# A change to a kernel

A Trainium2 kernel in raw Bass. Each change is traced through the code before it is run; then its result is given, and at the end why.

## The inputs

From the reference program:

~~~python
kernel_name = 'mk_gnn_resnorm_d2_gnn_r8_f4b518'
~~~

The reference program's inputs, by name, type and shape:

~~~text
x: float32 [6250, 160]
src: int32 [100000]
dst: int32 [100000]
edge_attr_10: float32 [100000, 10]
edge_attr_32: float32 [100000, 32]
edge_attr_4: float32 [100000, 4]
node_vec1: float32 [6250, 1]
L0_gnn_W1: float32 [64, 8, 64]
L0_gnn_W2: float32 [32, 8, 64]
L0_gnn_W3: float32 [64, 8, 32]
L0_gnn_W4: float32 [32, 8, 32]
L0_gnn_Wm: float32 [160, 160]
L0_gnn_bm: float32 [160]
L0_gnn_Wu: float32 [320, 160]
L0_gnn_bu: float32 [160]
L1_gnn_W_si0: float32 [64, 64]
L1_gnn_W_si1: float32 [32, 32]
L1_gnn_W_l1_0: float32 [64, 64]
L1_gnn_W_l1_1: float32 [32, 32]
L1_gnn_W_l2_00: float32 [64, 64]
L1_gnn_W_l2_10: float32 [32, 64]
L1_gnn_W_l2_01: float32 [64, 32]
L1_gnn_W_l2_11: float32 [32, 32]
L1_gnn_W_fc1: float32 [10, 100]
L1_gnn_W_fc2: float32 [100, 192]
~~~

## The kernel

This version passes the check below. Parts that the changes do not touch are left out, as marked.

~~~python
import math
from contextlib import ExitStack
import concourse.bass as bass
from concourse import mybir
F32 = mybir.dt.float32
I32 = mybir.dt.int32
BF16 = mybir.dt.bfloat16
ALU = mybir.AluOpType
ACT = mybir.ActivationFunctionType
AX = mybir.AxisListType
P = 128
NODES, EDGES = 6250, 100000
BLOCKS = 50
NODE_ROWS = BLOCKS * P
TILES = 784
PAD_NODE = NODES
CHUNK = 16
CHUNKS = TILES // CHUNK
WINDOW = 4
SPAN = 40
FAST_BLOCKS = -(-NODES // P)
TPB = 5
BLOCK_EDGES = TPB * P
HALF = BLOCK_EDGES // 2
SUB = 32
SUBS = P // SUB
TAIL = CHUNK * P
SMALL_BLOCKS = SUBS * FAST_BLOCKS
# ... lines 29 to 44 left out
K3 = 1.0 / math.sqrt(S * 8) / math.sqrt(2.0)
K4 = 1.0 / math.sqrt(V * 8) / math.sqrt(2.0)
class Chain:
    def __init__(self, eng, sem, base=0):
        self.eng, self.sem, self.base, self.n = eng, sem, base, 0
    def step(self, ins):
        self.n += 1
        return ins.then_inc(self.sem, 1)
    def settle(self):
        self.eng.wait_ge(self.sem, self.base + self.n)
# ... lines 55 to 61 stand in the diff
        for lead, fn in stages:
# ... lines 63 to 76 stand in the diff
def choose(eng, order, fast, slow):
    odd = eng.value_load(order[0:1, 0:1], min_val=0, max_val=1)
    with eng.If(odd == 0):
        fast(eng)
    with eng.Else():
        slow(eng)
class Shared:
    pass
def build_program(nc, t, out):
    ctx = ExitStack()
    with ctx:
# ... lines 88 to 99 left out
        v.placed = dram("placed", (FAST_BLOCKS * SLOTS, RW))
        v.sums1 = [dram(f"sums1_{r}", (TABLE_ROWS, UW)) for r in range(COPIES)]
        v.y_table = dram("y_table", (FAST_BLOCKS * P, D))
        v.block_start = nc.dram_tensor("block_start", (2 * P, 1), I32).ap()
        v.length_parts = nc.dram_tensor("length_parts", (30, TILES * P + TAIL), BF16).ap()
        v.chunk_group = nc.dram_tensor("chunk_group", (CHUNKS + 1, 1), I32).ap()
        v.tile_slot = nc.dram_tensor("tile_slot", (1, TILES + 4), I32).ap()
        v.split_rows = nc.dram_tensor("split_rows", (2, TILES * P), BF16).ap()
        v.tile_base = dram("tile_base", (CHUNKS, CHUNK))
# ... lines 109 to 134 left out
        v.before = sb("before", [P, P])
        v.earlier = sb("earlier", [P, CHUNK, CHUNK])
        v.held = [sb(f"held{k}", [P, FAST_BLOCKS]) for k in range(2)]
# ... lines 138 to 147 left out
        v.block_base = sb("block_base", [P, SMALL_BLOCKS])
# ... lines 149 to 155 left out
def setup_phase(nc, t, v):
    with ExitStack() as local:
# ... lines 158 to 181 left out
        with nc.Block() as block:
            @block.sync
            def _(sp):
                def load(dst, src):
                    n_loads[0] += 1
                    sp.dma_start(dst, src).then_inc(loaded, 16)
                load(v.w1[:], t["w1"])
                load(v.w3[:], t["w3"])
                load(v.w_node0[:], t["w_node0"])
                load(v.w_node1[:], t["w_node1"])
                for i in range(3):
                    load(v.w2[32 * i:32 * i + 32, :], t["w2"])
                    load(v.w4[32 * i:32 * i + 32, :], t["w4"])
                load(v.wm_t[:, 0, :], t["wm_t"][0:P, :])
                load(v.wm_t[0:32, 1, :], t["wm_t"][P:D, :])
                load(v.wu_bot[:, 0, :], t["wu_bot"][0:P, :])
                load(v.wu_bot[0:32, 1, :], t["wu_bot"][P:D, :])
                load(v.wu_s[:], t["wu_top"][0:S, :])
                load(v.wu_v[:], t["wu_top"][S:D, :])
                load(v.bu[:], t["bu"])
                load(v.w_out0[:], t["w_out0"])
                load(v.w_out1[:], t["w_out1"])
                load(v.fc1[:], t["fc1"])
                load(v.fc2[:], t["fc2"])
                load(v.src_int[:], t["src_cols"])
                load(v.dst_int[:], t["dst_cols"])
                load(v.a_col[:], t["a_cols"])
                sp.dma_start(lengths[:], t["e10_t"].rearrange("r e -> (r e)").rearrange("(p q) -> p q", p=P)).then_inc(lengths_in, 16)
                sp.wait_ge(zeroed, 2)
                for j in range(3):
                    for i in range(3):
                        load(fc1_all[32 * j + 10 * i:32 * j + 10 * i + 10, :], t["fc1"])
                load(v.w_post[0:S, 0:64], t["w_out0"][0:S, :])
                load(v.w_post[S:P, 64:96], t["w_out1"][0:S, :])
                for i in range(3):
                    load(v.w_post[32 * i:32 * i + 32, 96 + 32 * i:128 + 32 * i], t["w_out1"][S:96, :])
                load(v.w_post[96:128, 192:256], t["w_out0"][S:96, :])
                load(v.w_post[0:32, 256:320], t["w_out0"][S:96, :])
                load(v.w_post[32:64, 320:384], t["w_out0"][S:96, :])
                sp.wait_ge(zeroed, 3)
                sp.dma_start(v.placed.rearrange("(a s) d -> a s d", s=SLOTS)[:, LEAST:, :].rearrange("a (p r) d -> p a (r d)", p=P),
                             zeros[:].unsqueeze(1).broadcast_to([P, FAST_BLOCKS, TAIL_ROWS * RW // P])).then_inc(cleared, 16)
# ... lines 224 to 229 left out
            def _(pool):
# ... lines 231 to 234 left out
                pool.iota(v.block_base[:], [[SUB, SMALL_BLOCKS]], base=0, channel_multiplier=0, allow_small_or_imprecise_dtypes=True)
# ... lines 236 to 249 left out
            def _(dve):
# ... lines 251 to 297 left out
            def _(pe):
# ... lines 299 to 304 left out
def products_phase(nc, t, v):
    with ExitStack() as local:
# ... lines 307 to 316 left out
        hot = [v.sb(f"r_hot{k}", [P, FAST_BLOCKS, CHUNK], F32, local) for k in range(2)]
        count = [v.sb(f"r_count{k}", [P, FAST_BLOCKS], F32, local) for k in range(2)]
        ties = [v.sb(f"r_ties{k}", [P, CHUNK, CHUNK], F32, local) for k in range(2)]
        tied = [v.sb(f"r_tied{k}", [P, CHUNK], F32, local) for k in range(2)]
        picked = v.sb("r_picked", [P, CHUNK, FAST_BLOCKS], F32, local)
# ... lines 322 to 328 left out
        with nc.Block() as block:
            @block.gpsimd
            def _(pool):
                for k in range(2):
                    pool.memset(g[k][:], 0.0).then_inc(blank, 1)
                with pool.Fori(0, BLOCKS // 2) as i:
                    for k in range(2):
# ... lines 336 to 342 left out
                        chain.step(pool.tensor_tensor(tied[k][:], ties[k][:, :, 0:1].rearrange("p a b -> p (a b)"), ties[k][:, :, 1:2].rearrange("p a b -> p (a b)"), ALU.add))
            @block.sync
            def _(sp):
                sp.wait_ge(blank, 2)
                sp.sem_inc(g_free, 2)
                def load(i, k):
# ... lines 349 to 352 left out
                def store(i, k):
# ... lines 354 to 357 left out
                def landed(i, k):
                    sp.wait_ge(g_out[k], i * 16 + 16)
                    sp.sem_inc(g_free, 1)
                skewed(sp, BLOCKS, 2, (3, load), (1, store), (0, landed))
            @block.tensor
            def _(pe):
                pe.sem_inc(banks_full, 4)
                with pe.Fori(0, BLOCKS // 2) as i:
                    for k in range(2):
# ... lines 367 to 380 left out
                        pe.matmul(bank[7][:, 256:256 + FAST_BLOCKS], v.before[:], count[k][:], start=True, stop=False)
                        pe.matmul(bank[7][:, 256:256 + FAST_BLOCKS], v.ones[:], v.held[k][:], start=False, stop=True).then_inc(banks_full, 1)
# ... lines 383 to 387 left out
            def _(act):
                act.sem_inc(act_done, 2)
                with act.Fori(0, BLOCKS // 2) as i:
# ... lines 391 to 401 left out
            def _(dve):
                dve.sem_inc(dve_done, 2)
                dve.sem_inc(rank_chain, 8)
                with dve.Fori(0, BLOCKS // 2) as i:
                    for k in range(2):
# ... lines 407 to 411 left out
                        dve.tensor_tensor(hot[k][:], own.unsqueeze(1).broadcast_to([P, FAST_BLOCKS, CHUNK]),
                                          v.count_row[:, 0:FAST_BLOCKS].unsqueeze(2).broadcast_to([P, FAST_BLOCKS, CHUNK]), ALU.is_equal).then_inc(hot_ready, 1)
# ... lines 414 to 423 left out
                        dve.tensor_tensor(picked[:], hot[k][:].rearrange("p a t -> p t a"),
                                          bank[7][:, 256:256 + FAST_BLOCKS].unsqueeze(1).broadcast_to([P, CHUNK, FAST_BLOCKS]), ALU.mult).then_inc(dve_done, 1)
                        dve.wait_ge(dve_done, b * 2 + 4)
                        chain.step(dve.tensor_tensor(v.held[1 - k][:], v.held[k][:], count[k][:], ALU.add))
# ... lines 428 to 431 left out
                        chain.step(dve.scalar_tensor_tensor(v.slot[:, at], v.bucket[:, at], float(SLOTS), place[:], ALU.mult, ALU.add))
def windows_phase(nc, t, v):
    with ExitStack() as local:
        grid = v.sb("grid", [CHUNKS, CHUNK, P], I32, local)
        part_int = v.sb("part_int", [CHUNKS, 2, CHUNK * P], I32, local)
        part = v.sb("part", [CHUNKS, 2, CHUNK * P], BF16, local)
        misfit = v.sb("misfit", [FAST_BLOCKS, 4], F32, local)
        held_summed = v.sem("held_summed", local)
        misfit_ready = v.sem("misfit_ready", local)
        next_first = v.sb("next_first", [CHUNKS, 1], I32, local)
        falls = v.sb("falls", [CHUNKS, CHUNK * P], F32, local)
        fall = v.sb("fall", [CHUNKS, 4], F32, local)
# ... lines 444 to 462 left out
        small = v.sb("small", [CHUNKS, 8, CHUNK], F32, local)
        least, most, base, over, rel = (small[:, n, :] for n in range(5))
        ints = v.sb("ints", [CHUNKS, 3, CHUNK], I32, local)
        chunk = v.sb("chunk", [CHUNKS, 4], F32, local)
        chunk_int = v.sb("chunk_int", [CHUNKS, 2], I32, local)
        zero_int = v.sb("zero_int", [1, 1], I32, local)
        odd = v.sb("odd", [CHUNKS, 1], I32, local)
# ... lines 470 to 480 left out
        with nc.Block() as block:
            @block.sync
            def _(sp):
                sp.dma_start(grid[:], t["dst_rows"].rearrange("(c j) e -> c j e", j=CHUNK)).then_inc(grid_in, 16)
                sp.dma_start(next_first[:], t["dst_flat"][CHUNK * P:CHUNK * P * (CHUNKS + 1), :].rearrange("(c e) a -> c (e a)", c=CHUNKS)[:, 0:1], allow_slow_non_contiguous=True).then_inc(grid_in, 16)
                sp.dma_start(tile_last[:], t["dst_cols"][P - 1:P, :].broadcast_to([P, TILES])).then_inc(lasts_in, 16)
                sp.wait_ge(tables_ready, 1)
                sp.dma_start(v.chunk_group[0:CHUNKS, :], chunk_int[:, 0:1]).then_inc(tables_out, 16)
                sp.dma_start(v.chunk_group[CHUNKS:, :], zero_int[:]).then_inc(tables_out, 16)
# ... lines 490 to 494 left out
                for n in range(2):
                    sp.dma_start(v.split_rows[n, :].rearrange("(c e) -> c e", c=CHUNKS), part[:, n, :]).then_inc(tables_out, 16)
# ... lines 497 to 503 left out
            def _(pool):
# ... lines 505 to 512 left out
            def _(dve):
                chain = Chain(dve, chain_sem)
                chain.step(dve.memset(zero_int[:], 0))
                chain.step(dve.memset(zero_slots[:], 0))
                dve.wait_ge(lasts_in, 16)
                dve.wait_ge(iotas, 3)
                for n in range(4):
                    chain.step(dve.tensor_scalar(junk[:, n, :], tile_last[:], bound[:, n:n + 1], None, ALU.is_lt, ALU.add, accum_out=full_tiles[:, n:n + 1]))
# ... lines 521 to 524 left out
                for n, mask in enumerate((-64, 63)):
                    chain.step(dve.tensor_scalar(part_int[:, n, :], nodes, mask, None, ALU.bitwise_and))
# ... lines 527 to 529 left out
                chain.step(dve.tensor_reduce(least, grid[:], AX.X, ALU.min))
                chain.link(dve.tensor_reduce(most, grid[:], AX.X, ALU.max))
# ... lines 532 to 536 left out
                chain.step(dve.tensor_scalar(chunk_int[:, 0:1], chunk[:, 1:2], 0.25, None, ALU.mult))
                chain.link(dve.tensor_scalar(rel, base, chunk[:, 1:2], 0.25, ALU.subtract, ALU.mult))
                chain.step(dve.tensor_scalar(small[:, 5, :], rel, float(SPAN - WINDOW), 0.0, ALU.subtract, ALU.max))
                chain.link(dve.tensor_tensor(over, most, base, ALU.subtract))
                chain.link(dve.tensor_scalar(small[:, 6, :], over, float(4 * WINDOW - 1), 0.0, ALU.subtract, ALU.max))
                chain.link(dve.tensor_tensor(small[:, 7, :], small[:, 5, :], small[:, 6, :], ALU.add))
                chain.step(dve.tensor_reduce(chunk[:, 2:3], small[:, 7, :], AX.X, ALU.add))
# ... lines 544 to 546 left out
                chain.step(dve.tensor_scalar(chunk[:, 3:4], chunk_int[:, 1:2], float(SPAN), None, ALU.mult))
# ... lines 548 to 554 left out
                chain.step(dve.tensor_tensor(falls[:, 0:CHUNK * P - 1], nodes[:, 0:CHUNK * P - 1], nodes[:, 1:], ALU.is_gt))
                chain.link(dve.tensor_tensor(fall[:, 0:1], nodes[:, CHUNK * P - 1:], next_first[:], ALU.is_gt))
                chain.link(dve.tensor_reduce(fall[:, 1:2], falls[:, 0:CHUNK * P - 1], AX.X, ALU.max))
                chain.step(dve.tensor_tensor(fall[:, 2:3], fall[:, 0:1], fall[:, 1:2], ALU.add))
                dve.wait_ge(nodes_in, 64)
                for n in range(4):
                    chain.step(dve.tensor_scalar(junk[:, n, 0:P], edge_nodes[:, n, :], bound[:, n:n + 1], None, ALU.is_lt, ALU.add, accum_out=inside[:, n:n + 1]))
                chain.step(dve.tensor_scalar(full_tiles[:], full_tiles[:], float(TILES - 1), float(P), ALU.min, ALU.mult))
# ... lines 563 to 568 left out
                chain.step(dve.tensor_scalar(misfit[:, 0:1], violations[0:FAST_BLOCKS, 16:17], float(SLOTS), 0.0, ALU.subtract, ALU.max))
                chain.link(dve.tensor_scalar(misfit[:, 1:2], violations[0:FAST_BLOCKS, 16:17], -1.0, float(LEAST), ALU.mult, ALU.add))
# ... lines 571 to 577 left out
            def _(pe):
                pe.wait_ge(counted, 1)
                pe.matmul(violations[0:FAST_BLOCKS, 16:17], v.held[BLOCKS % 2][:], v.ones[:, 0:1], start=True, stop=True).then_inc(held_summed, 1)
                pe.wait_ge(excess_ready, 1)
                pe.wait_ge(misfit_ready, 1)
                pe.matmul(violations[0:1, 0:1], chunk[:, 2:3], v.ones[0:CHUNKS, 0:1], start=True, stop=False)
                pe.matmul(violations[0:1, 0:1], misfit[:, 3:4], v.ones[0:FAST_BLOCKS, 0:1], start=False, stop=True).then_inc(violations_summed, 1)
                for k in range(2):
                    pe.matmul(violations[0:1, 8:9], excess[:, k:k + 1], v.ones[:, 0:1], start=(k == 0), stop=False)
                pe.matmul(violations[0:1, 8:9], fall[:, 2:3], v.ones[0:CHUNKS, 0:1], start=False, stop=True).then_inc(order_summed, 1)
def normalise(dve, act_wait, chain, raw, stats, outs, signal, passed):
# ... lines 589 to 594 left out
    for out_view, in_view in outs:
        chain.step(dve.tensor_scalar(out_view, in_view, stats[:, 6:7], stats[:, 10:11], ALU.subtract, ALU.mult))
    chain.settle()
def layer0(nc, t, v):
    with ExitStack() as local:
        U = COPIES
        N = 4
# ... lines 602 to 606 left out
        placed_rows = [flat[:, ROWS * RW * k:ROWS * RW * (k + 1)].rearrange("p (j d) -> p j d", d=RW) for k in range(N)]
        tables = [flat[:, COPIES * MW * k:COPIES * MW * (k + 1)].rearrange("p (r d) -> p r d", d=MW) for k in range(N)]
# ... lines 609 to 624 left out
        each = lambda name, shape: [v.sb(f"{name}{k}", shape, F32, local) for k in range(N)]
# ... lines 626 to 657 left out
        loads = [v.sem(f"n_loads{k}", local) for k in range(N)]
        blocks_in = [v.sem(f"n_blocks_in{k}", local) for k in range(N)]
        stores = [v.sem(f"n_stores{k}", local) for k in range(N)]
# ... lines 661 to 677 left out
        with nc.Block() as block:
            def nodes_sync(sp, fast):
                sp.sem_inc(stored, N)
                def load_rows(i, k):
                    b = i * N + k
                    if fast:
# ... lines 684 to 689 left out
                def load(i, k):
                    at = bass.ds((i * N + k) * P, P)
                    sp.wait_ge(raw_chain, (i * N + k) * 3 + 1)
                    sp.dma_start(x[k][:], t["x"][at, :]).then_inc(loads[k], 16)
                    sp.dma_start(xs[k][:], t["x_t"][0:S, at]).then_inc(loads[k], 16)
                    sp.dma_start(xv[k][:], t["x_t"][S:D, at]).then_inc(loads[k], 16)
                def store(i, k):
                    sp.wait_ge(outs_ready, i * N + k + 3)
                    sp.dma_start(v.y_table[bass.ds((i * N + k) * P, P), :], y[k][:]).then_inc(stores[k], 16)
# ... lines 699 to 705 stand in the diff
                    if free is not None:
                        sp.wait_ge(expanded, free)
                    half = (c % 2) * SPAN
                    sp.dma_start(windows[:, bass.ds(half, SPAN), :],
                                 v.products.rearrange("(g n) (b c) -> (n b) g c", n=4, b=NB)[:, bass.ds(group, SPAN), :]).then_inc(chunk_landed, 16)
                def load_batch(i, h):
                    sp.wait_ge(built, i * CHUNK + 4 * h + 4)
                    edges = bass.ds(i * (CHUNK * P) + h * (4 * P), 4 * P)
                    sp.dma_start(id_rows[h][:], v.split_rows[:, edges]).then_inc(edges_in[h], 16)
                    for n in range(4):
                        sp.dma_start(features[h][32 * n:32 * n + 32, :, :].rearrange("p a b -> p (a b)"), t["e32_t"][:, edges]).then_inc(edges_in[h], 16)
                load_chunk(0)
                sp.wait_ge(chunk_landed, 16)
# ... lines 719 to 725 stand in the diff
                    for h in range(2):
                        load_batch(c + 1, h)
                    sp.wait_ge(chunk_landed, c * 16 + 32)
                    sp.sem_inc(chunk_ready, 1)
                for h in range(2, 4):
                    load_batch(CHUNKS - 1, h)
                sp.wait_ge(f_done, TILE_RING + TILES)
                sp.sem_inc(agg_full, N)
                nodes_sync(sp, True)
            def slow_sync(sp):
# ... lines 736 to 739 left out
                with sp.Fori(0, TILES // U) as i:
# ... lines 741 to 746 left out
                sp.sem_inc(sums_full, N)
                nodes_sync(sp, False)
            @block.sync
            def _(sp):
                choose(sp, v.scattered_order, fast_sync, slow_sync)
            def fast_gpsimd(pool):
                pool.sem_inc(f_done, TILE_RING)
                def scatter(i, k):
                    if k % TILE_RING == 0:
                        pool.wait_ge(slots_taken, i * 2 + k // TILE_RING + 1)
                    pool.wait_ge(copied, i * CHUNK + k + 5)
                    pool.sem_inc(passed, 1)
                    pool.indirect_dma_start(v.placed[:, :], bass.IndirectOffsetOnAxis(slots_now[k // TILE_RING][:, k % TILE_RING:k % TILE_RING + 1], 0),
                                            message[:, k % TILE_RING, :], None).then_inc(scattered[k % TILE_RING], 16)
# ... lines 761 to 767 stand in the diff
                def gather(i, k):
                    tile = i * U + k
                    pool.wait_ge(messages, tile + 1)
                    pool.wait_ge(idx_ready, tile + 1)
                    pool.sem_inc(passed, 1)
                    pool.indirect_dma_start(rows[k % 2].rearrange("p b d -> p (b d)"), None, v.products[:, :],
                                            bass.IndirectOffsetOnAxis(source_idx[k][:, 0:1], 0)).then_inc(rows_in[k], 16)
                def scatter(i, k):
                    tile = i * U + k
# ... lines 777 to 782 left out
                with pool.Fori(0, TILES // U) as i:
                    for k in range(U):
                        gather(i, k)
                        if k:
                            scatter(i, k - 1)
                    scatter(i, U - 1)
            @block.gpsimd
            def _(pool):
                choose(pool, v.scattered_order, fast_gpsimd, slow_gpsimd)
            def nodes_vector(dve, fast):
                dve.sem_inc(raw_chain, 3 * N)
                dve.sem_inc(outs_ready, 2)
                def select(i, k):
                    b = i * N + k
                    dve.wait_ge(blocks_in[k], i * 16 + 16)
                    dve.wait_ge(agg_full, b + N - 1)
# ... lines 799 to 803 left out
                def measure(i, k):
                    b = i * N + k
                    chain = Chain(dve, raw_chain, b * 3 + 3 * N)
# ... lines 807 to 812 left out
                def norm(i, k):
                    b = i * N + k
# ... lines 815 to 818 left out
                    chain.step(dve.tensor_scalar(xn_parts[k][:, 0:S], raw[k][:, 0:S], mean, scale, ALU.subtract, ALU.mult))
                    chain.step(dve.tensor_scalar(xn_parts[k][:, S:D].rearrange("p (i c) -> p i c", i=3),
# ... lines 821 to 823 left out
                def finish(i, k):
                    b = i * N + k
                    a = v.a_col[:, bass.ds(b, 1)]
                    dve.wait_ge(outs_full, b + 1)
                    dve.wait_ge(stored, b + 1)
                    out = p_out[k % 2]
                    parts = out[:, 128:320].rearrange("p (i w) -> p i w", i=3)
                    dve.tensor_scalar(y[k][:, 0:S], out[:, 0:S], a, None, ALU.mult)
                    dve.tensor_scalar(y[k][:, S:D].rearrange("p (i c) -> p i c", i=3), parts[:, :, 0:V], a, None, ALU.mult)
                    own = v.own[:, bass.ds(b, 1), :].rearrange("p a d -> p (a d)")
                    dve.scalar_tensor_tensor(own[:, 0:S], out[:, S:128], a, xn_parts[k][:, 0:S], ALU.mult, ALU.add)
# ... lines 835 to 841 stand in the diff
                dve.memset(message[:, :, D:MW], 1.0).then_inc(ones_set, 1)
                dve.sem_inc(built, 16)
                def build(i, k):
                    tile, h, q = i * CHUNK + k, k // 4, k % 4
                    if k % TILE_RING == 0:
                        dve.wait_ge(f_done, tile + 1)
                        dve.tensor_copy(slots_now[k // TILE_RING][:], v.slot[:, bass.ds(tile, TILE_RING)]).then_inc(slots_taken, 1)
                    dve.wait_ge(edges_in[h], i * 80 + 80)
                    dve.wait_ge(ids_spread, i * 4 + h + 1)
                    dve.wait_ge(expanded, tile + 13)
                    for j in range(WINDOW):
# ... lines 853 to 859 stand in the diff
                dve.memset(flat[:, 0:17 * MW], 0.0).then_inc(zeroed, 1)
                dve.memset(msg[:, :, D:MW], 1.0).then_inc(ones_set, 1)
                dve.wait_ge(ones_set, 1)
                dve.sem_inc(messages, 2)
                with dve.Fori(0, TILES // U) as i:
                    for k in range(U):
                        tile = i * U + k
                        chain = Chain(dve, prepared, tile * STEPS)
                        dve.wait_ge(scatter_done, tile + 1)
                        dve.tensor_copy(source_idx[k][:], v.dst_int[:, bass.ds(tile, 1)]).then_inc(idx_ready, 1)
# ... lines 870 to 873 left out
                        chain.step(dve.tensor_tensor(target_idx[k][:], dup[:, k:k + 1], v.src_col[:, bass.ds(tile, 1)], ALU.max))
# ... lines 875 to 881 left out
            def _(dve):
                choose(dve, v.scattered_order, fast_vector, slow_vector)
            def nodes_tensor(pe, fast):
                def sum_rows(i, k):
                    b = i * N + k
# ... lines 887 to 891 left out
                def turn_sums(i, k):
                    b = i * N + k
                    pe.wait_ge(loads[k], i * 48 + 48)
                    if fast:
# ... lines 896 to 907 left out
                    pe.wait_ge(raw_chain, b * 3 + 3 * N - 5)
# ... lines 909 to 911 left out
                def update(i, k):
                    pe.wait_ge(sums_turned, i * N + k + 3)
                    pe.matmul(p_h[k % 2], at_a[k][:], v.wmu_a[:], start=False, stop=False)
                    pe.matmul(p_h[k % 2], at_b[k][:], v.wmu_b[:], start=False, stop=True).then_inc(h_full, 1)
                def turn_xn(i, k):
                    b = i * N + k
# ... lines 918 to 920 left out
                    pe.transpose(p_xn[k % 2][0:S, 0, :], xn_parts[k][:, 0:S], v.ident[:])
                    for c in range(3):
                        last = pe.transpose(p_xn[k % 2][0:V, 1 + c, :], xn_parts[k][:, S + 32 * c:S + 32 * c + 32], v.ident[:])
                    last.then_inc(xn_full, 1)
                def outputs(i, k):
                    b = i * N + k
                    pe.wait_ge(xn_turned, b + 3)
                    pe.wait_ge(outs_ready, b + 1)
                    pe.matmul(p_out[k % 2][:, 0:128], xn_s[k][:], v.w_node0[:], start=True, stop=True)
                    for c in range(3):
# ... lines 931 to 937 stand in the diff
                slots = [0] * CHUNK
                def load_slots(i):
                    _, slots[:] = nc.values_load_multi_w_load_instructions(
                        v.tile_slot[:, bass.ds(i * CHUNK + 4, CHUNK)], engines=(mybir.EngineType.PE,), min_val=0, max_val=2 * SPAN - WINDOW)
                def spread_ids(i, k):
                    if k % 4:
                        return
                    h = k // 4
                    pe.wait_ge(edges_in[h], i * 80 + 80)
                    pe.wait_ge(built, i * CHUNK + 4 * h + 12)
                    pe.matmul(p_node[h % 2].rearrange("p a b -> p (a b)"), v.ones2[:], id_rows[h][:], start=True, stop=True).then_inc(ids_spread, 1)
                slots[CHUNK - 1] = pe.value_load(v.tile_slot[:, 3:4], min_val=0, max_val=2 * SPAN - WINDOW)
                pe.sem_inc(expanded, CHUNK)
                def expand(i, k):
                    tile, q = i * CHUNK + k, k % 4
                    slot = slots[(k - 1) % CHUNK]
                    pe.wait_ge(chunk_ready, i + 1)
                    pe.wait_ge(built, tile + 17)
                    pe.wait_ge(copied, tile + 1)
                    for j in range(WINDOW):
# ... lines 958 to 964 stand in the diff
                pe.sem_inc(sums_ready, U)
                with pe.Fori(0, TILES // U) as i:
                    for k in range(U):
                        tile = i * U + k
                        pe.wait_ge(messages, tile + 3)
                        pe.matmul(summed[k][:, 0:MW], same[:, k, :], msg[:, k, :], start=True, stop=True).then_inc(sums_ready, 1)
                pe.wait_ge(totals, TILES)
                nodes_tensor(pe, False)
            @block.tensor
            def _(pe):
                choose(pe, v.scattered_order, fast_tensor, slow_tensor)
            def nodes_scalar(act, fast):
                act.sem_inc(sums_turned, 2)
                act.sem_inc(xn_turned, 2)
                def copy_agg(i, k):
                    act.wait_ge(agg_full, i * N + k + N + 1)
                    act.copy(agg[k][:], p_agg[k % 2]).then_inc(agg_taken, 1)
                def copy_sums(i, k):
                    act.wait_ge(sums_full, i * N + k + (1 if fast else N + 1))
                    act.copy(at_a[k][:], p_turn[k % 2][:, 0, :])
                    act.copy(at_b[k][:], p_turn[k % 2][0:33, 1, :]).then_inc(sums_turned, 1)
                def root(i, k):
                    act.wait_ge(var_ready, i * N + k + 1)
                    act.activation(stats[k][:, 9:10], stats[k][:, 8:9], ACT.Sqrt).then_inc(rooted, 1)
                def copy_xn(i, k):
                    act.wait_ge(xn_full, i * N + k + 1)
# ... lines 991 to 997 stand in the diff
                act.sem_inc(copied, U)
                act.wait_ge(ones_set, 1)
                def copy_messages(i, k):
                    tile, q = i * CHUNK + k, k % 4
                    if q == 0:
                        act.wait_ge(f_done, tile + 4)
# ... lines 1004 to 1010 stand in the diff
                    for k in range(U):
                        tile = i * U + k
                        act.wait_ge(scatter_done, tile + 1)
                        act.wait_ge(sums_ready, tile + 5)
                        act.copy(total[:, k, :], summed[k][:, 0:MW]).then_inc(totals, 1)
                nodes_scalar(act, False)
            @block.scalar
            def _(act):
                choose(act, v.scattered_order, fast_scalar, slow_scalar)
def layer1_edges(nc, t, v):
    with ExitStack() as local:
# ... lines 1022 to 1039 left out
        sums_t = v.sb("sums_t", [P, 3, 4, SUBS, SUB], F32, local)
# ... lines 1041 to 1088 left out
        BODY = SUBS * TPB
        ALL = SMALL_BLOCKS * TPB
        def block_end(fn):
            def at(i, k):
                if k % TPB == TPB - 1:
                    fn(i, k // TPB, i * SUBS + k // TPB)
            return at
        def group_end(fn):
            def at(i, k):
                if k == BODY - 1:
                    fn(i)
            return at
        with nc.Block() as block:
            def fast_sync(sp):
                sp.sem_inc(hid_full, 4)
                sp.sem_inc(weighed, BODY)
                sp.wait_ge(padded, 2)
                def load_block(i, q):
                    b = i * SUBS + q
                    first = sp.value_load(v.block_start[bass.ds(b, 1), :], min_val=0, max_val=TILES * P)
                    edges = bass.ds(first, BLOCK_EDGES)
                    sp.wait_ge(weighed, b * TPB + TPB)
                    sp.sem_inc(passed_sp, 1)
                    sp.dma_start(b_rec[q][:].rearrange("p j a -> p (j a)"), t["records"][edges, :].rearrange("(p j) a -> p (j a)", p=P)).then_inc(rec_in[q], 16)
                    sp.wait_ge(hid_full, b * 2 + 2)
# ... lines 1114 to 1120 stand in the diff
                    for h in range(TABLE_ROWS // P // 3):
                        sp.dma_start(v.sums1[r].rearrange("(p a) d -> p (a d)", p=P)[:, h * 3 * UW:(h + 1) * 3 * UW],
                                     msg[:, 0:3, :, :].rearrange("p a g c -> p (a g c)")).then_inc(cleared, 16)
                with sp.Fori(0, TILES // U) as i:
                    for k in range(U):
                        tile = i * U + k
                        sp.wait_ge(sums_ready, tile + 1)
                        sp.dma_start(attr[:, k, :], t["e4_cols"][:, bass.ds(tile, 1), :].rearrange("p a b -> p (a b)")).then_inc(edges_in[k], 16)
                        sp.dma_start(lengths[:, k, :], t["e10_t"][:, bass.ds(tile * P, P)]).then_inc(edges_in[k], 16)
                        sp.dma_start(targets[:, k, :], t["dst_rows"][bass.ds(tile, 1), :].broadcast_to([P, P])).then_inc(edges_in[k], 16)
            @block.sync
            def _(sp):
                choose(sp, v.unblocked_order, fast_sync, slow_sync)
            def fast_gpsimd(pool):
                def gather(i, k):
                    q, j = k // TPB, k % TPB
                    if j == 0:
                        pool.wait_ge(rec_in[q], i * 16 + 16)
                    pool.wait_ge(weighed, i * BODY + k + BODY - R + 1)
# ... lines 1140 to 1146 stand in the diff
                def gather(i, k):
                    pool.wait_ge(sums_ready, i * U + k + 1)
                    pool.wait_ge(idx_ready, i * U + k + 1)
                    pool.sem_inc(passed, 1)
                    pool.indirect_dma_start(y[:, k, :], None, v.y_table[:, :],
                                            bass.IndirectOffsetOnAxis(source_idx[k][:, 0:1], 0)).then_inc(y_in[k], 16)
                def scatter(i, k):
                    pool.wait_ge(totals, i * U + k + 1)
                    pool.sem_inc(passed, 1)
                    pool.indirect_dma_start(v.sums1[k][:, :], bass.IndirectOffsetOnAxis(target_idx[k][:, 0:1], 0),
                                            total[:, k, :], None, compute_op=ALU.add).then_inc(scattered[k], 16)
                def landed(i, k):
                    pool.wait_ge(scattered[k], i * 16 + 16)
                    pool.sem_inc(scatter_done, 1)
                skewed(pool, TILES, U, (3, gather), (1, scatter), (0, landed))
            @block.gpsimd
            def _(pool):
                choose(pool, v.unblocked_order, fast_gpsimd, slow_gpsimd)
            def fast_vector(dve):
                for q in range(2):
                    dve.memset(b_lengths[q][:], 0.0).then_inc(padded, 1)
                def localise(i, q):
                    b = i * SUBS + q
                    dve.wait_ge(rec_in[q], i * 16 + 16)
                    dve.tensor_scalar(b_column[q][:], b_rec[q][:, :, 1], v.block_base[:, bass.ds(b, 1)], None, ALU.subtract).then_inc(columns, 1)
                def select(i, k):
                    q, j, r, tile = k // TPB, k % TPB, k % R, i * BODY + k
                    if j == 0:
                        dve.wait_ge(columns, i * SUBS + q + 1)
                    dve.wait_ge(added, tile + BODY - R + 1)
# ... lines 1177 to 1181 left out
                def tile_after(i, q):
                    i, q = i + (q + 1) // SUBS, (q + 1) % SUBS
                    return None if isinstance(i, int) and i * SUBS + q >= SMALL_BLOCKS else (i, q)
                def weigh(i, k):
                    r, tile = k % R, i * BODY + k
                    w = p_rad[k % 4]
                    dve.wait_ge(y_in[r], i * (16 * BODY // R) + 16 * (k // R) + 16)
# ... lines 1189 to 1194 left out
                def finish(i):
# ... lines 1196 to 1200 left out
                    whole = block_whole[:, S:D].rearrange("p (c i) -> p i c", i=3)
                    chain.step(dve.scalar_tensor_tensor(block_whole[:, 0:S], p_res[:, 0:S], a, own[:, 0:S], ALU.mult, ALU.add))
                    chain.link(dve.scalar_tensor_tensor(whole, p_res[:, S:D].rearrange("p (i c) -> p i c", i=3), a, vectors, ALU.mult, ALU.add))
                    dve.sem_inc(passed_dve, 1)
                    chain.step(dve.tensor_copy(own, block_whole[:]))
                    chain.link(dve.bn_stats(block_stats[:, 0:6], block_whole[:]))
                    dve.sem_inc(passed_dve, 1)
                    chain.link(dve.bn_aggr(block_stats[:, 6:8], block_stats[:, 0:6]))
                    dve.sem_inc(passed_dve, 1)
# ... lines 1210 to 1216 stand in the diff
                dve.sem_inc(parts_dve, 2)
                def prepare(i, k):
                    tile = i * U + k
                    chain = Chain(dve, prep_chain, tile * 3)
                    dve.wait_ge(scatter_done, tile + 1)
                    dve.wait_ge(edges_in[k], i * 48 + 48)
                    dve.wait_ge(sums_ready, tile + 1)
                    chain.link(dve.tensor_scalar(same[:, k, :], targets[:, k, :], v.dst_col[:, bass.ds(tile, 1)], None, ALU.is_equal))
                    dve.tensor_copy(source_idx[k][:], v.src_int[:, bass.ds(tile, 1)]).then_inc(idx_ready, 1)
                    chain.link(dve.tensor_tensor_reduce(out=scratch[:, k, :], in0=same[:, k, :], in1=v.dump_before[:], scale=1.0, scalar=0.0,
                                                        op0=ALU.mult, op1=ALU.max, accum_out=dup[:, k:k + 1]))
                    chain.step(dve.tensor_tensor(target_idx[k][:], dup[:, k:k + 1], v.dst_col[:, bass.ds(tile, 1)], ALU.max))
                def weigh(i, k):
# ... lines 1230 to 1238 left out
                    chain.step(dve.tensor_scalar(w2e[:, k, :], w[:, 128:160], e0, None, ALU.mult))
                    chain.link(dve.tensor_scalar(dot[:, k, 0, :], y1[:, 0, :], attr[:, k, 1:2], None, ALU.mult))
                    chain.step(dve.tensor_tensor(msg[:, k, 1:4, S:96], y1, w2e[:, k, :].unsqueeze(1).broadcast_to([P, 3, V]), ALU.mult))
# ... lines 1242 to 1245 left out
                skewed(dve, TILES, U, (1, prepare), (0, weigh))
            @block.vector
            def _(dve):
                choose(dve, v.unblocked_order, fast_vector, slow_vector)
            def fast_tensor(pe):
                pe.sem_inc(added, BODY)
# ... lines 1252 to 1254 left out
                def hide(i, k):
# ... lines 1256 to 1258 left out
                    b = i * SUBS + q
# ... lines 1260 to 1263 left out
                def radial(i, k):
                    q, j, tile = k // TPB, k % TPB, i * BODY + k
                    if j == 0:
                        pe.wait_ge(hid_done, (i * SUBS + q) * 2 + 3)
                    pe.wait_ge(weighed, tile + BODY - 3)
                    pe.matmul(p_rad[k % 4][:, 0:192], b_hidden[q % 2][:, j, :], v.fc2[:], start=True, stop=True).then_inc(rad_full, 1)
                def add_up(i, k):
                    q, j, r, tile = k // TPB, k % TPB, k % R, i * BODY + k
                    if j == 0:
                        pe.wait_ge(sums_taken, i * SUBS + q + 1)
                    pe.wait_ge(weighed, tile + BODY + 1)
                    pe.matmul(p_acc[q % 2][:, 0:MSG], f_hot[:, r, :, :].rearrange("p s n -> p (s n)"), f_msg[:, r, :],
                              start=(j == 0), stop=(j == TPB - 1)).then_inc(added, 1)
                def turn(i, q, b):
# ... lines 1278 to 1284 left out
                    pe.transpose(p_trans[0:64, 256:384], block_sums[q % 2][:, 256:320], v.ident[:]).then_inc(sums_turned, 1)
                def combine(i):
                    pe.wait_ge(turned_taken, i * SUBS + SUBS + 1)
                    pe.wait_ge(end_dve, i * 6 + 2)
                    def scaled_by(n, s, rows=P):
                        return sums_t[0:rows, n, s, :, :].rearrange("p b n -> p (b n)")
                    pe.matmul(p_res[:, 0:S], scaled_by(0, 0), v.w_post[:, 0:64], start=True, stop=False)
                    pe.matmul(p_res[:, S:D], scaled_by(1, 0), v.w_post[:, 96:192], start=False, stop=False)
                    for c in range(3):
                        pe.matmul(p_res[:, S + 32 * c:S + 32 * c + 32], scaled_by(0, 1 + c), v.w_post[:, 64:96], start=False, stop=False)
# ... lines 1295 to 1301 stand in the diff
                    pe.wait_ge(edges_in[k], i * 48 + 48)
                    pe.wait_ge(hidden_ready, i * U + k + 1)
                    pe.matmul(p_hid[k % 2][0:100, 0:P], v.fc1[:], lengths[:, k, :], start=True, stop=True).then_inc(hidden_psum, 1)
                def radial(i, k):
                    tile = i * U + k
                    pe.wait_ge(hidden_ready, tile + 3)
                    pe.wait_ge(parts_dve, tile + 1)
                    pe.matmul(p_w[k % 2][:, 0:192], hidden[:, k, :], v.fc2[:], start=True, stop=True).then_inc(rad_full, 1)
                def add_up(i, k):
                    tile = i * U + k
# ... lines 1312 to 1315 left out
                skewed(pe, TILES, U, (2, hide), (1, radial), (0, add_up))
            @block.tensor
            def _(pe):
                choose(pe, v.unblocked_order, fast_tensor, slow_tensor)
            def fast_scalar(act):
# ... lines 1321 to 1323 left out
                def rectify(i, k):
# ... lines 1325 to 1327 left out
                    b = i * SUBS + q
                    if c == 0:
                        act.wait_ge(rad_full, b * TPB + TPB)
                    act.wait_ge(hid_full, b * 2 + c + 5)
                    act.activation(b_hidden[q % 2][:, :, 64 * c:64 * c + 64], p_bhid[0:100, 0:HALF].rearrange("h (p j) -> h j p", j=TPB), ACT.Relu).then_inc(hid_done, 1)
                def take_sums(i, q, b):
                    act.wait_ge(added, b * TPB + TPB + BODY)
                    act.wait_ge(sums_turned, b + 1)
                    act.copy(block_sums[q % 2][:], p_acc[q % 2][:, 0:MSG]).then_inc(sums_taken, 1)
                def take_turned(i, q, b):
                    act.wait_ge(sums_turned, b + 3)
# ... lines 1339 to 1345 stand in the diff
                    tile = i * U + k
                    act.wait_ge(hidden_psum, tile + 1)
                    act.wait_ge(sums_ready, tile + 1)
                    act.activation(hidden[:, k, :], p_hid[k % 2][0:100, 0:P], ACT.Relu).then_inc(hidden_ready, 1)
                def weigh(i, k):
                    tile = i * U + k
                    act.wait_ge(prods, tile + 1)
                    act.activation(msg[:, k, 0, 0:S], prod[:, k, 0, :], ACT.Copy, scale=attr[:, k, 0:1])
                    for c in range(3):
                        last = act.activation(msg[:, k, 1 + c, 0:S], prod[:, k, 1, :], ACT.Copy, scale=attr[:, k, 1 + c:2 + c])
# ... lines 1356 to 1361 left out
                skewed(act, TILES, U, (3, rectify), (1, weigh), (0, copy_totals))
            @block.scalar
            def _(act):
                choose(act, v.unblocked_order, fast_scalar, slow_scalar)
def layer1_nodes(nc, t, v, out):
    with ExitStack() as local:
# ... lines 1368 to 1385 left out
        variance, deviation, scale = [v.sb(f"f_{name}", [P, FAST_BLOCKS], F32, local) for name in ("variance", "deviation", "scale")]
# ... lines 1387 to 1390 left out
        with nc.Block() as block:
            def blocks(eng, body):
                with eng.Fori(0, FULL // 2) as i:
# ... lines 1394 to 1417 left out
            def _(sp):
# ... lines 1419 to 1439 left out
            def _(pe):
# ... lines 1441 to 1454 left out
            def _(act):
                choose(act, v.unblocked_order, fast_scalar, slow_scalar)
            def fast_vector(dve):
                dve.tensor_scalar_add(variance[:], v.moments[:, 0:FAST_BLOCKS, 1], EPS).then_inc(spread_ready, 1)
# ... lines 1459 to 1465 left out
            def slow_vector(dve):
                def body(i, ks):
                    for k in ks:
# ... lines 1469 to 1473 left out
                        chain.step(dve.scalar_tensor_tensor(raw[k][:, 0:S], p_o[k][:, 0:S], a, own[:, 0:S], ALU.mult, ALU.add))
# ... lines 1475 to 1483 left out
            def _(dve):
# ... lines 1485 to 1531 left out
~~~

## The check

Each version is built for the chip and then run in the instruction-level simulator with its race detector on. The run must end, and the outputs must be finite and agree with the reference within bounds. A version can fail by a data race, a semaphore race, a deadlock, NaN or inf, wrong values, a read of memory that it has not written, or a refusal by the build. The simulator fills memory that was never written with NaN and refuses most reads of bytes that still belong to an earlier tile. The race detector takes semaphore waits and drains, with what follows from them, as order. Queue order serves between TensorE's matmuls and transposes, except in the row-tile case below; on another engine it does not order a compute instruction's write after an earlier compute instruction's read, whatever the distance. It also counts as data races, when nothing orders them, two engines on one PSUM bank and 32-partition quadrant, reads included; two matmuls from different row tiles of one tiling mode into one bank and quadrant; and two Pool instructions in which different Q7 cores both read or both write the same 16 partitions, the cores being counted from each operand's start partition. A wait on an engine's compute instruction covers its earlier compute instructions. Most reads of SBUF or PSUM bytes last written under another tensor's name are refused, padding included.

## Change 1, to the kernel above

~~~diff
--- before.py
+++ after.py
@@ -55,7 +55,15 @@
     def link(self, ins):
         self.step(ins)
         self.settle()
-def skewed(eng, tiles, unroll, *stages, at_body=None):
+def unrolled(eng, tiles, unroll, *stages, at_body=None):
+    most = max(lead for lead, _ in stages)
+    for step in range(tiles):
+        if at_body and step % unroll == 0:
+            at_body(step // unroll)
+        for lead, fn in stages:
+            if step + lead < tiles:
+                fn((step + lead) // unroll, (step + lead) % unroll)
+def skewed(eng, tiles, unroll, *stages):
     most = max(lead for lead, _ in stages)
     loops = (tiles - max(most, 1)) // unroll
     for step in range(-most, 0):
@@ -63,14 +71,10 @@
             if step + lead >= 0:
                 fn((step + lead) // unroll, (step + lead) % unroll)
     with eng.Fori(0, loops) as i:
-        if at_body:
-            at_body(i)
         for k in range(unroll):
             for lead, fn in stages:
                 fn(i + (k + lead) // unroll, (k + lead) % unroll)
     for step in range(loops * unroll, tiles):
-        if at_body and step % unroll == 0:
-            at_body(step // unroll)
         for lead, fn in stages:
             if step + lead < tiles:
                 fn((step + lead) // unroll, (step + lead) % unroll)
@@ -699,7 +703,7 @@
                 def landed(i, k):
                     sp.wait_ge(stores[k], i * 16 + 16)
                     sp.sem_inc(stored, 1)
-                skewed(sp, FAST_BLOCKS, N, (6 if fast else 4, load_rows), (4, load), (1, store), (0, landed))
+                (unrolled if fast else skewed)(sp, FAST_BLOCKS, N, (6 if fast else 4, load_rows), (4, load), (1, store), (0, landed))
             def fast_sync(sp):
                 def load_chunk(c, free=None):
                     group = sp.value_load(v.chunk_group[bass.ds(c, 1), :], min_val=0, max_val=NODE_ROWS // 4 - SPAN)
@@ -719,7 +723,7 @@
                 sp.sem_inc(chunk_ready, 1)
                 for h in range(2):
                     load_batch(0, h)
-                with sp.Fori(0, CHUNKS - 1) as c:
+                for c in range(CHUNKS - 1):
                     for h in range(2, 4):
                         load_batch(c, h)
                     load_chunk(c + 1, c * CHUNK + CHUNK)
@@ -761,7 +765,7 @@
                 def landed(i, k):
                     pool.wait_ge(scattered[k % TILE_RING], i * 32 + 16 * (k // TILE_RING) + 16)
                     pool.sem_inc(f_done, 1)
-                skewed(pool, TILES, CHUNK, (3, scatter), (0, landed))
+                unrolled(pool, TILES, CHUNK, (3, scatter), (0, landed))
             def slow_gpsimd(pool):
                 pool.wait_ge(cleared, 16 * 3 * COPIES)
                 pool.sem_inc(scatter_done, U)
@@ -835,7 +839,7 @@
                     dve.scalar_tensor_tensor(own[:, S:D].rearrange("p (c i) -> p i c", i=3), parts[:, :, V:64], a,
                                              xn_parts[k][:, S:D].rearrange("p (i c) -> p i c", i=3), ALU.mult, ALU.add).then_inc(outs_ready, 1)
                 if fast:
-                    skewed(dve, FAST_BLOCKS, N, (4, select), (1, norm), (2, measure), (0, finish))
+                    unrolled(dve, FAST_BLOCKS, N, (4, select), (1, norm), (2, measure), (0, finish))
                 else:
                     skewed(dve, FAST_BLOCKS, N, (1, norm), (2, measure), (0, finish))
             def fast_vector(dve):
@@ -853,7 +857,7 @@
                         last = dve.scalar_tensor_tensor(spread[:, q, j, :], p_node[h % 2][:, q, :], v.window_node[:, j, bass.ds(tile, 1)],
                                                         features[h][:, q, :], ALU.is_equal, ALU.mult)
                     last.then_inc(built, 1)
-                skewed(dve, TILES, CHUNK, (0, build))
+                unrolled(dve, TILES, CHUNK, (0, build))
                 dve.wait_ge(expanded, CHUNK + TILES)
                 nodes_vector(dve, True)
             def slow_vector(dve):
@@ -931,7 +935,7 @@
                         last = pe.matmul(p_out[k % 2][:, 128 + 64 * c:192 + 64 * c], xn_v[k][:, c, :], v.w_node1[:], start=True, stop=True)
                     last.then_inc(outs_full, 1)
                 if fast:
-                    skewed(pe, FAST_BLOCKS, N, (4, sum_rows), (3, turn_sums), (2, update), (1, turn_xn), (0, outputs))
+                    unrolled(pe, FAST_BLOCKS, N, (4, sum_rows), (3, turn_sums), (2, update), (1, turn_xn), (0, outputs))
                 else:
                     skewed(pe, FAST_BLOCKS, N, (3, turn_sums), (2, update), (1, turn_xn), (0, outputs))
             def fast_tensor(pe):
@@ -958,7 +962,7 @@
                         last = pe.matmul(p_msg[q][:, 0:D], spread[:, q, j, :], windows[:, bass.ds(slot + j, 1), :].rearrange("p a b -> p (a b)"),
                                          start=(j == 0), stop=(j == WINDOW - 1))
                     last.then_inc(expanded, 1)
-                skewed(pe, TILES, CHUNK, (5, spread_ids), (1, expand), at_body=load_slots)
+                unrolled(pe, TILES, CHUNK, (5, spread_ids), (1, expand), at_body=load_slots)
                 pe.wait_ge(copied, U + TILES)
                 nodes_tensor(pe, True)
             def slow_tensor(pe):
@@ -991,7 +995,7 @@
                     act.copy(xn_s[k][:], p_xn[k % 2][0:S, 0, :])
                     act.copy(xn_v[k][:], p_xn[k % 2][0:V, 1:4, :]).then_inc(xn_turned, 1)
                 if fast:
-                    skewed(act, FAST_BLOCKS, N, (4, copy_agg), (3, copy_sums), (2, root), (1, copy_xn))
+                    unrolled(act, FAST_BLOCKS, N, (4, copy_agg), (3, copy_sums), (2, root), (1, copy_xn))
                 else:
                     skewed(act, FAST_BLOCKS, N, (3, copy_sums), (2, root), (1, copy_xn))
             def fast_scalar(act):
@@ -1004,7 +1008,7 @@
                         act.copy(message[:, k % TILE_RING:k % TILE_RING + 4, MW:RW], v.local[:, bass.ds(tile, 4)].unsqueeze(2))
                     act.wait_ge(expanded, tile + CHUNK + 1)
                     act.copy(message[:, k % TILE_RING, 0:D], p_msg[q][:, 0:D]).then_inc(copied, 1)
-                skewed(act, TILES, CHUNK, (1, copy_messages))
+                unrolled(act, TILES, CHUNK, (1, copy_messages))
                 nodes_scalar(act, True)
             def slow_scalar(act):
                 with act.Fori(0, TILES // U) as i:
@@ -1114,7 +1118,7 @@
                     sp.sem_inc(passed_sp, 1)
                     for n in range(3):
                         sp.dma_start(b_lengths[q % 2][32 * n:32 * n + 30, :], v.length_parts[:, edges]).then_inc(lengths_in[q % 2], 16)
-                skewed(sp, SMALL_BLOCKS, SUBS, (0, load_block))
+                unrolled(sp, SMALL_BLOCKS, SUBS, (0, load_block))
             def slow_sync(sp):
                 sp.wait_ge(zeroed, 1)
                 for r in range(COPIES):
@@ -1140,7 +1144,7 @@
                     pool.sem_inc(passed, 1)
                     pool.indirect_dma_start(f_y[:, k % R, :], None, v.y_table[:, :],
                                             bass.IndirectOffsetOnAxis(b_rec[q][:, j, 0:1], 0)).then_inc(y_in[k % R], 16)
-                skewed(pool, ALL, BODY, (0, gather))
+                unrolled(pool, ALL, BODY, (0, gather))
             def slow_gpsimd(pool):
                 pool.wait_ge(cleared, CLEARS)
                 pool.sem_inc(scatter_done, U)
@@ -1210,7 +1214,7 @@
                     chain.step(dve.tensor_copy(v.moments[:, bass.ds(i, 1), :].rearrange("p a d -> p (a d)"), block_stats[:, 6:8]))
                 dve.sem_inc(end_dve, 6)
                 localise(0, 0)
-                skewed(dve, ALL, BODY, (9, select), (8, weigh), (0, group_end(finish)))
+                unrolled(dve, ALL, BODY, (9, select), (8, weigh), (0, group_end(finish)))
             def slow_vector(dve):
                 dve.memset(msg[:], 0.0).then_inc(zeroed, 1)
                 dve.wait_ge(cleared, CLEARS)
@@ -1295,7 +1299,7 @@
                     pe.matmul(p_res[:, 0:S], scaled_by(1, 1), v.w_post[:, 192:256], start=False, stop=False)
                     pe.matmul(p_res[:, 0:S], scaled_by(2, 2, 64), v.w_post[0:64, 256:320], start=False, stop=False)
                     pe.matmul(p_res[:, 0:S], scaled_by(2, 3, 64), v.w_post[0:64, 320:384], start=False, stop=True).then_inc(combined, 1)
-                skewed(pe, ALL, BODY, (14, hide), (9, radial), (6, add_up), (4, block_end(turn)), (1, group_end(combine)))
+                unrolled(pe, ALL, BODY, (14, hide), (9, radial), (6, add_up), (4, block_end(turn)), (1, group_end(combine)))
             def slow_tensor(pe):
                 pe.sem_inc(sums_ready, U)
                 def hide(i, k):
@@ -1339,7 +1343,7 @@
                     act.wait_ge(combined, i + 1)
                     act.copy(sums_t[:, 0:2, :, q, :], p_trans[:, 0:256].rearrange("p (a s n) -> p a s n", a=2, s=4))
                     act.copy(sums_t[0:64, 2, :, q, :], p_trans[0:64, 256:384].rearrange("p (s n) -> p s n", s=4)).then_inc(turned_taken, 1)
-                skewed(act, ALL, BODY, (14, rectify), (5, block_end(take_sums)), (3, block_end(take_turned)))
+                unrolled(act, ALL, BODY, (14, rectify), (5, block_end(take_sums)), (3, block_end(take_turned)))
             def slow_scalar(act):
                 act.sem_inc(hidden_ready, 2)
                 def rectify(i, k):
~~~

### Trace

1. The diff, hunk by hunk.
- Helpers: new `unrolled`, a Python loop over `range(tiles)`. `skewed` keeps its prologue, `Fori` and tail, and loses `at_body`.
- `nodes_sync`: fast path to `unrolled`, leads 6, 4, 1, 0; touches `loads`, `blocks_in`, `stores`, `stored`.
- `fast_sync`: `sp.Fori(0, CHUNKS - 1)` becomes a Python `for`; touches `windows`, `id_rows`, `features`, `chunk_ready`.
- `fast_gpsimd`: leads 3, 0; `scattered`, `f_done`, `v.placed`.
- `nodes_vector`: leads 4, 1, 2, 0; `raw_chain`, `outs_ready`.
- `fast_vector`: `build`, lead 0; `spread`, `built`.
- `nodes_tensor`: leads 4, 3, 2, 1, 0; `p_turn`, `p_h`, `p_xn`, `p_out`.
- `fast_tensor`: leads 5, 1, with `load_slots`; `p_node`, `p_msg`, `ids_spread`, `expanded`.
- `nodes_scalar`: leads 4, 3, 2, 1. `fast_scalar`: lead 1; `message`, `copied`.
- Layer 1 fast paths: sync lead 0, Pool gather lead 0, vector 9/8/0, tensor 14/9/6/4/1, scalar 14/5/3.

2. The two helpers compared. `skewed` opens with `for step in range(-most, 0)` and, under `if step + lead >= 0`, calls `fn((step + lead) // unroll, (step + lead) % unroll)`. With `(5, spread_ids), (1, expand)` that gives steps -5 to -1: `spread_ids` for tiles 0 to 4 and `expand` for tile 0. The new helper has `for step in range(tiles)`, so its first step is 0, where lead 5 gives tile 5 and lead 1 gives tile 1. `most` is computed and never used. Question: does anything else issue tiles 0 to lead-1 of a stage? The printed callers pass the stages straight in, and the only direct call in them beforehand is `localise(0, 0)` in layer 1. So each stage of lead L loses its first L tiles.

3. A lead-0 stage loses nothing. `build` has lead 0, so all 784 tiles are issued. The gather and `load_block` of layer 1 are also complete. The suspicion concerns only stages with a positive lead.

4. `fast_tensor`, first trips. Before the loop: `pe.sem_inc(expanded, CHUNK)` makes `expanded` 16. Step 0: `load_slots(0)`. Then `spread_ids(0, 5)`: `if k % 4: return`, so nothing. Then `expand(0, 1)`: tile 1, `pe.wait_ge(chunk_ready, i + 1)` needs 1, then `pe.wait_ge(built, tile + 17)` needs 18. The first real `spread_ids` call would be k = 8, at step 3, after `expand` of tiles 1, 2 and 3.

5. `built` by hand. `dve.sem_inc(built, 16)` gives 16. Each `build` adds 1 through `last.then_inc(built, 1)`. The value 18 therefore requires `build(0, 0)` and `build(0, 1)` to finish.

6. `build(0, 0)` by hand. k % TILE_RING is 0, so `dve.wait_ge(f_done, tile + 1)` needs 1; `pool.sem_inc(f_done, TILE_RING)` is issued first on Pool, so this passes. `dve.wait_ge(edges_in[h], i * 80 + 80)` needs 80 on `edges_in[0]`: `load_batch(0, 0)` issues one `id_rows` DMA and four `features` DMAs, 5 x 16 = 80, after `built` >= 4, which holds. Next `dve.wait_ge(ids_spread, i * 4 + h + 1)` needs 1. The printed increment of `ids_spread` is on the matmul of `spread_ids`. That instruction for h = 0 is no longer issued, and the first one remaining stands behind `expand(0, 1)` on the same queue.

7. The cycle. PE is held at `built` >= 18; DVE is held at `ids_spread` >= 1; PE's only instruction that could raise `ids_spread` lies after its own wait. Could another engine supply either count? `built` and `ids_spread` are raised in the printed lines only by DVE and PE respectively. The wait of `build` came before this change with a prologue matmul `spread_ids(0, 0)`, whose waits were `edges_in[0]` >= 80 and `built` >= 12, both satisfiable at the start. Without it, the cycle does not depend on timing.

8. The other engines at that moment. ACT starts at `copy_messages(0, 1)`: q = 1, then `act.wait_ge(expanded, tile + CHUNK + 1)` needs 18 against 16: held. Pool starts at `scatter(0, 3)`: `copied` >= 8; the initial value is U, which is COPIES, and that number is left out. Since ACT is held, `copied` does not rise beyond it. Tile 0's message is in any case never produced, which would also leave `landed(0, 0)` waiting for `scattered[0]` >= 16 with `scatter(0, 0)` gone.

9. SP in the unrolled chunk loop, c = 0: `load_batch(0, 2)` waits `built` >= 12 and `load_batch(0, 3)` waits 16, both met. `load_chunk(1, 16)` waits `expanded` >= 16, met by the initial increment. It fills the second half of `windows`, slots 40 to 79, so it does not overwrite chunk 0. Then `load_batch(1, 0)` waits `built` >= 20: held. Does this SP code race with anything before the stall? No matmul has read `windows`, and `features[2]` and `features[3]` are other buffers. No race arises there. The Python `for` by itself leaves the same sequence of waits as the `Fori`, so this hunk alone is sound.

10. Which path runs? `choose` takes the fast branch when `odd == 0`. The slow branches keep `skewed` with its prologue and are unchanged. The values of the inputs are not printed, but the fast path of layer 0 needs edges with small spans of destinations, which the kernel's layout is plainly arranged for. If the slow branch of layer 0 ran, layer 1 has its own `v.unblocked_order` choice.

11. Layer 1's fast path, briefly. PE step 0 issues `hide` for 14, `radial` for 9 and `add_up` for 6; `radial` of tiles 0 to 8 is gone. DVE step 0 issues `select` for 9 and `weigh` for 8. Counts such as `pe.wait_ge(weighed, tile + BODY + 1)` for tile 6 need 27 with BODY = 4 x 5 = 20, while `weighed` starts at 20 and `weigh` of tiles 0 to 7 is dropped. The same omission stalls or miscounts here.

12. Build concerns. `load_slots` now runs 784 / 16 = 49 times in Python, loading 16 values each, and `load_block` 196 times on SP. Whether the registers holding them are recycled is not shown; the Trainium skill does not say. The earlier tail already issued `load_slots` outside the `Fori`, so the integer form of `bass.ds` is accepted. The SBUF tensors are the same, so no space changes. Long straight-line code is not itself refused by any printed rule.

13. Weighing. The dropped prologue is certain in the printed helper; its first consequence on the fast path is DVE at `ids_spread` >= 1 against PE at `built` >= 18, on every schedule. Wrong sums from missing tiles would come later and cannot be reached. A register refusal at build is possible but unsupported. The forecast is a deadlock in layer 0.

Verdict before the run: it deadlocks (chance of passing: 3 in 100).

### Result

The version deadlocked.

~~~text
DeadlockException: Deadlock detected!
simulate(): machine quiescent with 17 timeline(s) still parked — deadlock:
  core 0 I-16905: parked on SemWait { wait: SyncWait { sync_type: semaphore, id: 144, ant_name: Some("built"), wait_mode: sem_ge_imm, wait_value: Some(18), wait_reg: None }, receive_overhead_ns: 12 }
  core 0 I-3619: parked on SemWait { wait: SyncWait { sync_type: semaphore, id: 146, ant_name: Some("copied"), wait_mode: sem_ge_imm, wait_value: Some(8), wait_reg: None }, receive_overhead_ns: 8 }
  core 0 I-55891: parked on SemWait { wait: SyncWait { sync_type: semaphore, id: 145, ant_name: Some("expanded"), wait_mode: sem_ge_imm, wait_value: Some(18), wait_reg: None }, receive_overhead_ns: 8 }
[cut]
~~~

## Trying a fix

Step 2 finds it and step 7 gives the cycle. `built` 18 is PE in `expand(0, 1)`; `copied` 8 and `expanded` 18 are Pool and ACT, step 8. The message is cut. One repair in `unrolled`, steps from `-most`, restores every caller's missing stages.

~~~diff
--- before.py
+++ after.py
@@ -58,9 +58,9 @@
 def unrolled(eng, tiles, unroll, *stages, at_body=None):
     most = max(lead for lead, _ in stages)
-    for step in range(tiles):
-        if at_body and step % unroll == 0:
+    for step in range(-most, tiles):
+        if at_body and step >= 0 and step % unroll == 0:
             at_body(step // unroll)
         for lead, fn in stages:
-            if step + lead < tiles:
+            if 0 <= step + lead < tiles:
                 fn((step + lead) // unroll, (step + lead) % unroll)
 def skewed(eng, tiles, unroll, *stages):
~~~

The patched helper issues the old prologue, then every step in the old order, so `spread_ids(0, 0)` precedes `expand(0, 0)` and all initial counts match again. `load_slots` still starts at step 0, leaving `slots[CHUNK - 1]` for tile 0. The failing version already got through the build with its repeated register loads. The remaining risk is a slightly longer program or a left-out line that treats integer indices differently; both are small. Chance of passing: 91 in 100.

The patched version passed the check.

The pass confirms that the missing first calls caused the deadlock, and the check found no second fault behind it; the patched version was not run on a chip. The patch cures the fault: it restores calls and adds no wait beyond the ones in them. All the unrolled loops stay, so no part of the change is given up. No other place needs mending. The hunks ran together, so no run proves one of them alone.

## Why change 1 failed

The loop arithmetic decides the case: a stage of lead L must be called for its tiles 0 to L-1 before step 0, or by some other code. Before the change, the `for step in range(-most, 0)` prologue of `skewed` did that, and put `spread_ids(0, 0)` ahead of every `expand` on the PE queue.

A chip would hang too, since the unsatisfied semaphore waits stand in the program. The Trainium skill (Debugging Trainium Hangs) names an unsatisfiable set of dependencies or semaphore waits as a usual cause of a kernel hang.

The trace in hindsight. The forecast of a deadlock in layer 0 was right. Step 2 decided it by comparing the two helpers, and steps 4 to 7 closed the cycle. The result confirms the waits recounted in steps 4 and 8; the DVE wait on `ids_spread` in step 6 is not among the printed lines of the message and follows from the code. It also settles step 10's doubt, which rested on a guess about the inputs: the parked waits belong to the fast branch of layer 0. Step 12's doubt about registers at build is settled too, since the program reached the simulator. Step 8 left the value of U open. Step 11's layer 1 fault comes from the same helper, was not reached in the failing run, and is absent from the patched version.

To carry over. When a skewed loop with per-stage leads is rewritten as a flat Python loop, list the tiles each stage issues and check that tiles 0 to lead-1 are still issued, in a prologue or by other code, ahead of the steps that depend on them. Then compare the first wait of each engine with the increments that remain ahead of it.
